# A change to a kernel

A Trainium2 kernel in raw Bass. Each change is traced through the code before it is run; then its result is given, and at the end why.

## The inputs

From the reference program:

~~~python
kernel_name = 'mk_recurrent_d1_jaxref_r8_9c4b99'
~~~

The reference program's inputs, by name, type and shape:

~~~text
L0_attn_u: float32 [2, 1024, 512]
L0_attn_Lambda_ri: float32 [64, 2]
L0_attn_p_ri: float32 [64, 2]
L0_attn_q_ri: float32 [64, 2]
L0_attn_Vc_ri: float32 [64, 64, 2]
L0_attn_Ct_ri: float32 [1, 64, 2]
L0_attn_Bp: float32 [64, 1]
L0_attn_D: float32 [1]
L0_attn_log_step: float32 [1]
L0_ffn_w1: float32 [1376, 512]
L0_ffn_w3: float32 [1376, 512]
L0_ffn_w2: float32 [512, 1376]
L0_ffn_lora_A1: float32 [16, 512]
L0_ffn_lora_B1: float32 [1376, 16]
L0_ffn_lora_A3: float32 [16, 512]
L0_ffn_lora_B3: float32 [1376, 16]
L0_ffn_lora_A2: float32 [16, 1376]
L0_ffn_lora_B2: float32 [512, 16]
~~~

## The kernel

This version passes the check below. Parts that the changes do not touch are left out, as marked.

~~~python
from contextlib import ExitStack
import numpy as np
import concourse.bass as bass
from concourse import mybir
ALU = mybir.AluOpType
ACT = mybir.ActivationFunctionType
AXIS = mybir.AxisListType
F32 = mybir.dt.float32
F32R = mybir.dt.float32r
P = 128
D = 512
HID = 1376
R = 16
LORA_SCALE = 2.0
ROWS = 2048
NS = 64
BLK = 512
NBLK = ROWS // BLK
RT = BLK // P
DC = D // P
HT = (HID + P - 1) // P
EPS = 1e-5
COS, MASK, SIGN, MINUS_HALF, EULER, MINUS_ONE, EPSILON, EYE = 0, 8, 10, 11, 13, 14, 18, 24
MINUS_LOG_STEP, TWO_OVER_STEP, MINUS_RE, MINUS_IM = 0, 1, 2, 3
def hs(j):
    return min(P, HID - j * P)
PAIRED_FROM = 3
def group(t):
    if t < PAIRED_FROM:
        return t, hs(t)
    t0 = t - (t - PAIRED_FROM) % 2
    return t0, hs(t0) + hs(t0 + 1)
def group_end(t):
    return t if t < PAIRED_FROM else group(t)[0] + 1
def part_chunks(t):
    if t < PAIRED_FROM:
        return range(DC)
    h = t - group(t)[0]
    return range(h * DC // 2, (h + 1) * DC // 2)
def part_cols(t):
    return len(part_chunks(t)) * group(t)[1]
LINE = 256
def tile_units(t0):
    return -(-group(t0)[1] * 4 // LINE) * LINE // 4
JOINT = HT - 2
LAST = HID - (HT - 1) * P
APART = P // 2
SHARED = LAST - APART
JOINT_COLS = 2 * group(JOINT)[1]
JOINT_HI = {1: 0, 3: P + LAST}
JOINT_GATE, JOINT_LAST, JOINT_UP = (0, 2 * P + 2 * P), (P, 3 * P + 2 * P), (2 * P, 4 * P + 2 * P)
JOINT_APART = 3 * P
def up_units():
    tail = np.arange(JOINT * P, HID)
    return np.concatenate([np.arange(JOINT * P), tail[P + APART:], tail[:P], tail[P:P + APART]])
def w13_starts():
    at, top = {}, 0
    for t0 in sorted({group(t)[0] for t in range(HT)}):
        if t0 == JOINT:
            at[1, t0] = top
            top += DC * 2 * JOINT_COLS * 4
            continue
        for kind in (1, 3):
            at[kind, t0] = top
            top += 2 * DC * tile_units(t0) * 4
    return at, top
W13_AT, W13_BYTES = w13_starts()
PART_AT = [sum(part_cols(u) for u in range(t)) for t in range(HT)]
EARLY_TILES, EARLY_UNITS = 2, slice(2 * P, 5 * P)
WIDE = EARLY_UNITS.stop - EARLY_UNITS.start
REST = HID - EARLY_UNITS.stop
EARLY_ST, EARLY_MV = 2 * D + EARLY_TILES * P, D + 2 * WIDE
LATE_ST, LATE_MV = HID - EARLY_TILES * P, 2 * REST
EARLY_COLS = EARLY_ST + EARLY_MV
LORA_COLS = EARLY_COLS + LATE_ST + LATE_MV
STACK_PARTS = ((0, EARLY_ST), (EARLY_ST, EARLY_COLS), (EARLY_COLS, EARLY_COLS + LATE_ST), (EARLY_COLS + LATE_ST, LORA_COLS))
def a_col(kind, n):
    if kind == 2:
        return 2 * D + n * P if n < EARLY_TILES else EARLY_COLS + (n - EARLY_TILES) * P
    return (0 if kind == 1 else D) + n * P
def b_col(kind, t0):
    if kind == 2:
        return EARLY_ST
    other = 0 if kind == 1 else 1
    if t0 * P < EARLY_UNITS.stop:
        return EARLY_ST + D + other * WIDE + t0 * P - EARLY_UNITS.start
    return EARLY_COLS + LATE_ST + other * REST + t0 * P - EARLY_UNITS.stop
FIRST_COLS = {1: 2 * D, 3: 2 * D + 2 * P}
LORA_FIRST = 2 * D + 4 * P
LANES_EARLY, LANES = EARLY_COLS * R // P, LORA_COLS * R // P
STACK = ((1, 0), (0, 1), (0, 0))
STACK_STEP = P // R
FACTORS_BY_DVE = 832
PLAIN = {1: 1, 3: 1, 2: -1}
A_FIRST = {1: 0, 3: D}
FOLD_FIRST = [(1, 0), (3, 0), (1, 1), (3, 1)]
def folds(place, j):
    if j == 0 or j == HT - 1:
        return []
    if j == 1:
        return {"gate": [(2, 0), (1, 2)], "up": [(3, 2), (1, 3)], "down": [(2, 1)]}[place]
    if j == 2:
        return {"gate": [(1, 4)], "up": [(3, 3), (3, 4)], "down": [(2, 2)]}[place]
    if place == "down":
        return [(2, j)] if j < HT - 2 else [(2, HT - 2), (2, HT - 1)]
    return [(1 if place == "gate" else 3, j + 2)] if j < HT - 2 else []
FOLDS = FOLD_FIRST + [f for j in range(HT) for p in ("gate", "up", "down") for f in folds(p, j)]
FOLD_NO = {f: n for n, f in enumerate(FOLDS)}
POOL_LO = [(1, 3), (3, 3), (3, 4)]
DVE_LO = [f for f in FOLDS if f not in POOL_LO]
NORM_AT_FIRST = {(HT - 1, "up"): (0,), (HT - 1, "down"): (1,), "out": (2, 3)}
SPLIT_AT_FIRST = {(HT - 1, "down"): (0,), "out": (1, 2, 3)}
NORM_AT = {(5, "down"): (0,), (6, "down"): (1,), (7, "down"): (2,), (8, "down"): (3,), "out": ()}
SPLIT_AT = {(6, "down"): (0,), (7, "down"): (1,), (8, "down"): (2,), (9, "down"): (3,), "out": ()}
MOMENTS_AT_FIRST = {(4, "down"): (0,), (5, "down"): (1,), (6, "down"): (2, 3)}
MOMENTS_AT = {(r, "down"): (r,) for r in range(RT)}
RECIPROCAL_AT = [(2, "down"), (3, "down")]
KAPPA_AT = (4, "down")
K_PRODUCTS_AT = {(7, "gate"): (0, 1, 2), (7, "up"): (3,)}
K_SUMS_AT = {(7, "up"): slice(0, 2), (8, "gate"): slice(2, 4)}
TOEPLITZ_AT, TOEPLITZ_LO_AT = (9, "down"), (10, "gate")
K_PARTS = D // P
MIX_AT = {(3, "gate"): (0,), (5, "gate"): (1,), (6, "gate"): (2,), (7, "gate"): (3,)}
PAIRS = ((0, 1), (0, 2), (1, 2))
PAIR_AT, PAIR_LO_AT = {(4, "gate"): 0, (5, "gate"): 1, (7, "gate"): 2}, {(4, "up"): 0, (5, "up"): 1, (7, "up"): 2}
PRODUCTS_AT = {2: ((0, 0), (1, 1)), 4: ((0, 1),), 5: ((2, 2),), 6: ((0, 2),)}
PRODUCTS = 5
def spare_uses():
    uses = [("fold", f) for f in FOLD_FIRST]
    for j in range(HT):
        for place in ("gate", "up", "down"):
            uses += [("fold", f) for f in folds(place, j)]
            if (j, place) == KAPPA_AT:
                uses.append(("kappa",))
    return uses
def spare_table():
    table, count = {}, [0, 0]
    for n, use in enumerate(spare_uses()):
        table[use] = (n % 2, count[n % 2])
        count[n % 2] += 1
    for c in (0, 1):
        table["conv", 0, c] = (c, count[c])
    return table
SPARE = spare_table()
def spare(b, use, first):
    if first:
        return SPARE[use]
    bank, n = SPARE["conv", 0, use[2]]
    return bank, n + b
def s4_constants():
    L = D
# ... lines 152 to 160 left out
    powers = np.tile([-0.5, -0.5, np.e, -1.0, -1.0, -1.0, -1.0, EPS, EPS], (P, 1))
# ... lines 162 to 168 left out
def build(nc, x, xT, w1, w3, w2, lora, lora_early, lora_late, s4_lanes, s4_vc, s4_bp, s4_scalars, trig, lanes, dft, outT):
    ctx = ExitStack()
    with ctx:
        base = (nc.sbuf_base + 63) // 64 * 64
        def at(name, shape, off, dt=F32):
            return nc.alloc_sbuf_tensor_at(name, shape, dt, offset=base + off)
        top = [0]
        def put(name, shape, dt=F32, line=32):
            off = (top[0] + line - 1) // line * line
            top[0] = off + int(np.prod(shape[1:])) * 4
            return at(name, shape, off, dt)
# ... lines 180 to 251 left out
        k_row = nc.dram_tensor("k_row", [1, P + D], F32, kind="Internal")
        k_dram = nc.dram_tensor("k_scratch", [P, P + D], F32, kind="Internal")
        coef_dram = nc.dram_tensor("coef_scratch", [D], F32, kind="Internal")
        scales_dram = nc.dram_tensor("scales_scratch", [2, BLK], F32, kind="Internal")
        def bank(name):
            return ctx.enter_context(nc.psum_tensor(name, [P, BLK], F32))
# ... lines 258 to 261 left out
        OUT_ORDER, LAST_ORDER = (3, 2, 1, 0), (3, 0, 1, 2)
        HALVES = (slice(0, BLK // 2), slice(BLK // 2, BLK))
        last_halves = (conv[LAST_ORDER[3]], f[LAST_ORDER[0]])
        def sem(name):
            return ctx.enter_context(nc.semaphore(name))
# ... lines 267 to 272 left out
        s4_in, trig_in, bvec_in, dft_in = sem("s4_in"), sem("trig_in"), sem("bvec_in"), sem("dft_in")
        res0_in, res_in = sem("res0_in"), sem("res_in")
        scale_rows_in, tz_in = sem("scale_rows_in"), sem("tz_in")
        out_done, scales_stored, k_stored = sem("out_done"), sem("scales_stored"), sem("k_stored")
        stats_done, stats_seen, moments_ready = sem("stats_done"), sem("stats_seen"), sem("moments_ready")
        eps_added, rstd_ready, shift_step, shift_ready = map(sem, ("eps_added", "rstd_ready", "shift_step", "shift_ready"))
        first_eps, first_rstd, first_shift = sem("first_eps"), sem("first_rstd"), sem("first_shift")
        half_set, factors_dve, factors_pool = sem("half_set"), sem("factors_dve"), sem("factors_pool")
        xn_ready, xt_turned = sem("xn_ready"), sem("xt_turned")
        scaled, normed = sem("scaled"), sem("normed")
        xhi_done, xlo_done = sem("xhi_done"), sem("xlo_done")
        fold_ready, fold_added, whi_done = sem("fold_ready"), sem("fold_added"), sem("whi_done")
        wlo_done, wlo_pool = sem("wlo_done"), sem("wlo_pool")
        spread_hi, spread_lo = sem("spread_hi"), sem("spread_lo")
        spare_free = [sem("spare_free0"), sem("spare_free1")]
        h1_ready, h3_ready, silu_done, g_done = map(sem, ("h1_ready", "h3_ready", "silu_done", "g_done"))
        ghi_done, glo_done, g_used = map(sem, ("ghi_done", "glo_done", "g_used"))
        shared_moved, apart_moved, ups_added = sem("shared_moved"), sem("apart_moved"), sem("ups_added")
        g_cleared, table_loaded = sem("g_cleared"), sem("table_loaded")
        conv_ready, f_ready, gate_done, conv_used, res_done = map(
            sem, ("conv_ready", "f_ready", "gate_done", "conv_used", "res_done"))
        small_ready, den_ready, mag_ready, inv_ready, res_ready = map(
            sem, ("small_ready", "den_ready", "mag_ready", "inv_ready", "res_ready"))
        v_ready, kappa_ready, kappa_copied, coef_ready = map(sem, ("v_ready", "kappa_ready", "kappa_copied", "coef_ready"))
        coef_stored, coef_row_in = sem("coef_stored"), sem("coef_row_in")
        k_products, k_summed, k_done, k_spread = map(sem, ("k_products", "k_summed", "k_done", "k_spread"))
        tz_hi, tz_lo = sem("tz_hi"), sem("tz_lo")
        s4_step = sem("s4_step")
        pads_cleared = sem("pads_cleared")
        tsum_added, tsum_hi, tsum_done = sem("tsum_added"), sem("tsum_hi"), sem("tsum_done")
        prod_ready, mix_step, mix_done = sem("prod_ready"), sem("mix_step"), sem("mix_done")
        pair_step, pair_cast, pair_ready = sem("pair_step"), sem("pair_cast"), sem("pair_ready")
        joint = w13[:, W13_AT[1, JOINT] // 4:W13_BYTES // 4].rearrange("p (c u) -> p c u", c=DC)
        def joint_lows(j):
            c0, c1 = part_chunks(j)[0], part_chunks(j)[-1] + 1
            n = SHARED + P
            return [(joint[:, c0:c1, JOINT_LAST[1] + LAST:JOINT_LAST[1] + LAST + n], slice(0, n),
                     joint[:, c0:c1, JOINT_HI[3]:JOINT_HI[3] + n]),
                    (joint[:, c0:c1, JOINT_APART + APART:JOINT_APART + P], slice(n, n + APART),
                     joint[:, c0:c1, JOINT_APART:JOINT_APART + APART])]
        def w13_tile(kind, j, hl):
            t0 = group(j)[0]
            if t0 == JOINT:
                s = (JOINT_GATE if kind == 1 else JOINT_UP)[hl]
                return joint[:, :, s:s + P]
            n = DC * tile_units(t0)
            s = W13_AT[kind, t0] // 4 + hl * n
            u = (j - t0) * P
            return w13[:, s:s + n].rearrange("p (c u) -> p c u", c=DC)[:, :, u:u + P]
        def folded(kind, j, hl):
            if kind == 2:
                return w2f[0:hs(j), j, hl, :]
            t0, units = group(j)
            chunks = part_chunks(j)
            if t0 == JOINT:
                s = JOINT_HI[kind] if hl == 0 else JOINT_GATE[1]
                return joint[:, chunks[0]:chunks[-1] + 1, s:s + units]
            n = DC * tile_units(t0)
            s = W13_AT[kind, t0] // 4 + hl * n
            return w13[:, s:s + n].rearrange("p (c u) -> p c u", c=DC)[:, chunks[0]:chunks[-1] + 1, 0:units]
        def raw_slot(kind, j):
            return (kind - 1) * 2 + j % 2
        def raw_tile(kind, j):
            s = raw_slot(kind, j)
            if kind == 2:
                return raw[0:hs(j), s, :]
            return raw[:, s, 0:part_cols(j)].rearrange("p (c u) -> p c u", u=group(j)[1])
        def fold_cols(kind, j):
            return D if kind == 2 else part_cols(j)
        def wait_split(eng, kind, j):
            if (kind, j) in POOL_LO:
                eng.wait_ge(wlo_pool, POOL_LO.index((kind, j)) + 1)
            else:
                eng.wait_ge(wlo_done, DVE_LO.index((kind, j)) + 1)
        def resid(par, c):
            return xres[:, bass.ds(par * half_res + c * BLK, BLK)]
        def stack_rows(n, part):
            cols = slice(*STACK_PARTS[part])
            return lst[n:P:STACK_STEP, cols].bitcast(F32).rearrange("r (k c) -> r k c", k=P // R)
        def spread_part(hl, part):
            c0, c1 = STACK_PARTS[part]
            return spread_hl[:, hl, c0 * R // P:c1 * R // P].bitcast(F32)
        def gate_last(n):
            return gate[:, n, :] if n < 2 else rows_next[:, n - 2, :]
        def row_tile(b, r):
            if isinstance(b, int) and b < 2:
                return (xn, rows_1)[b][:, r, :]
            return rows_next[:, r % 2, :]
        def wait_residual(eng, b):
            if isinstance(b, int) and b == 0:
                eng.wait_ge(res0_in, 16)
            else:
                eng.wait_ge(res_in, 16 * b)
        def wait_group(eng, kind, j):
            for t in range(group(j)[0], group_end(j) + 1):
                wait_split(eng, kind, t)
        block = ctx.enter_context(nc.Block())
        @block.sync
        def _(sync):
            def load_rows(b, pair):
                src = x[bass.ds(b * BLK, BLK), :].rearrange("(p r) d -> p r d", r=RT)[:, 2 * pair:2 * pair + 2, :]
                if isinstance(b, int) and b < 2:
                    dst = rows_1[:, 2 * pair:2 * pair + 2, :]
                else:
                    sync.wait_ge(stats_done, b * RT + 2 * pair)
                    dst = rows_next[:, :, :]
                sync.dma_start(dst, src).then_inc(rows_in[pair], 16)
            def store_scales(b):
                sync.wait_ge(shift_ready, b * (RT // 2))
                sync.dma_start(scales_dram[:, :].rearrange("k (p r) -> p k r", r=RT), scales[:, :, :]) \
                    .then_inc(scales_stored, 16)
            def spread_scales(b):
                sync.wait_ge(scales_stored, 16 * b)
                row = bass.AP(tensor=scales_dram, offset=0, ap=[[0, P], [BLK, 2], [1, BLK]])
                sync.dma_start(scale_rows[:, :, :], row).then_inc(scale_rows_in, 16)
            def load_raw(kind, j):
                if j >= 2:
                    wait_split(sync, kind, j - 2)
                if kind == 2:
                    src = w2[j * P:j * P + hs(j), :]
                else:
                    src = (w1 if kind == 1 else w3)[:, PART_AT[j]:PART_AT[j] + part_cols(j)]
                s = raw_slot(kind, j)
                dst = raw[0:hs(j), s, :] if kind == 2 else raw[:, s, 0:part_cols(j)]
                sync.dma_start(dst, src).then_inc(raw_in[s], 16)
            def load_residual(b, par):
                dst = xres[:, bass.ds(par * half_res, DC * BLK)].rearrange("p (c r) -> p c r", c=DC)
                src = xT[:, :, bass.ds(b * BLK, BLK)]
                sync.dma_start(dst, src).then_inc(res0_in if isinstance(b, int) and b == 0 else res_in, 16)
            def store(b, par):
                for n, c in enumerate(OUT_ORDER):
                    sync.wait_ge(res_done, b * DC + n + 1)
                    sync.dma_start(outT[c * P:(c + 1) * P, bass.ds(b * BLK, BLK)], resid(par, c)).then_inc(out_done, 16)
            def load_tile(r):
                sync.dma_start(xn[:, r, :], x[r * P:(r + 1) * P, :]).then_inc(x_in[r], 16)
            load_tile(0)
            sync.wait_ge(factors_dve, 1)
            sync.wait_ge(factors_pool, 1)
            sync.dma_start(lr[0:P:STACK_STEP, :], lora).then_inc(lora_in, 16)
            sync.dma_start(lane_c[:, :], lanes).then_inc(const_in, 16)
            load_raw(1, 0)
            load_tile(3)
            load_raw(3, 0)
            sync.dma_start(spread[:, 0:LANES_EARLY], lora_early).then_inc(spread_in, 16)
            for kind, j in FOLD_FIRST[2:] + [(2, 0)]:
                load_raw(kind, j)
            sync.dma_start(lane_d[:, :], s4_lanes).then_inc(s4_in, 16)
            sync.dma_start(scal[:, :], s4_scalars.to_broadcast([P, 2])).then_inc(s4_in, 16)
            sync.dma_start(bp_sb[:, :], s4_bp.to_broadcast([P, NS])).then_inc(bvec_in, 16)
            sync.dma_start(vc_sb[:, :, :], s4_vc).then_inc(bvec_in, 16)
            sync.dma_start(spread[:, LANES_EARLY:LANES], lora_late).then_inc(late_in, 16)
            sync.wait_ge(spread_lo, 1)
            sync.wait_ge(stack_cleared, 2)
            for n, (st, _) in enumerate(STACK):
                sync.dma_start(stack_rows(n, 0), spread_part(st, 0)).then_inc(early_st_in, 16)
            early = [(1, 2), (3, 2), (1, 3), (2, 1), (3, 3)]
            for kind, j in early[:2]:
                load_raw(kind, j)
            sync.dma_start(trig_sb[:, :, :].rearrange("p a l -> p (a l)"), trig.to_broadcast([P, 2 * D])) \
                .then_inc(trig_in, 16)
            for kind, j in early[2:]:
                load_raw(kind, j)
            later = [f_ for f_ in FOLDS[len(FOLD_FIRST):] if f_ not in early + [(2, 0)]]
            for kind, j in later[:6]:
                load_raw(kind, j)
            load_rows(1, 0)
            load_rows(1, 1)
            for kind, j in later[6:14]:
                load_raw(kind, j)
            sync.dma_start(dft_sb[:, :, :], dft).then_inc(dft_in, 16)
            for kind, j in later[14:17]:
                load_raw(kind, j)
            sync.wait_ge(xt_turned, RT)
            load_residual(1, 1)
            for kind, j in later[17:]:
                load_raw(kind, j)
            store_scales(1)
            sync.wait_ge(fold_ready, len(FOLDS))
            spread_scales(1)
            load_residual(0, 0)
            store(0, 0)
            with sync.Fori(1, NBLK - 1) as b:
                load_rows(b + 1, 0)
                sync.wait_ge(out_done, b * (DC * 16))
                load_residual(b + 1, (b + 1) % 2)
                load_rows(b + 1, 1)
                store_scales(b + 1)
                spread_scales(b + 1)
                store(b, b % 2)
            b, par = NBLK - 1, (NBLK - 1) % 2
            parts = [(c, slice(0, BLK)) for c in LAST_ORDER[:3]] + [(LAST_ORDER[3], cols) for cols in HALVES]
            for i, (c, cols) in enumerate(parts):
                sync.wait_ge(res_done, b * DC + i + 1)
                sync.dma_start(outT[c * P:(c + 1) * P, b * BLK + cols.start:b * BLK + cols.stop], resid(par, c)[:, cols]) \
                    .then_inc(out_done, 16)
            sync.wait_ge(out_done, (NBLK * DC + 1) * 16)
        @block.scalar
        def _(act):
            def fold_hi(kind, j):
                act.wait_ge(fold_added, FOLD_NO[kind, j] + 1)
                if (kind, j) == (1, rows_tile):
                    act.wait_ge(stats_done, 2 * RT)
                nc.scalar.copy(folded(kind, j, 0), raw_tile(kind, j)).then_inc(whi_done, 1)
            def rows_hi(r):
                act.wait_ge(xt_turned, r + 1)
                nc.scalar.copy(xt[:, 0, 0, :, r * P:(r + 1) * P],
                               f[r][:, :].rearrange("p (c u) -> p c u", c=DC)).then_inc(xhi_done, 1)
            def next_hi(b, c, par):
                act.wait_ge(normed, (b - 1) * DC + c + 1)
                nc.scalar.copy(xt[:, par, 0, c, :], xnt[:, par, 1, c, :]).then_inc(xhi_done, 1)
            def hidden(b, j):
                t = b * HT + j
                act.wait_ge(h1_ready, t + 1)
                if not (isinstance(b, int) and t == 0):
                    act.wait_ge(glo_done, t)
                if j == HT - 1:
                    nc.scalar.activation(g[0:LAST, :], h1[0:LAST, :], ACT.Silu).then_inc(silu_done, 1)
                    if not isinstance(b, int) or b > 0:
                        act.wait_ge(g_done, b * HT)
                    nc.scalar.copy(ups[APART:LAST, :], h1[LAST:P, :]).then_inc(shared_moved, 1)
                    return
                nc.scalar.activation(g[:, :], h1[:, :], ACT.Silu).then_inc(silu_done, 1)
            def move_apart(b):
                act.wait_ge(h3_ready, b * HT + HT)
                nc.scalar.copy(ups[0:APART, :], h3[APART:P, :]).then_inc(apart_moved, 1)
            def hidden_hi(b, j):
                t = b * HT + j
                if j == HT - 1:
                    move_apart(b)
                act.wait_ge(g_done, t + 1)
                if j > 0:
                    act.wait_ge(g_used, b * (HT - 1) + j)
                elif not isinstance(b, int) or b > 0:
                    act.wait_ge(f_ready, b * DC)
                nc.scalar.copy(ghl[:, 0, :], g[:, :]).then_inc(ghi_done, 1)
            def spread_cast(landed, lanes_):
                act.wait_ge(landed, 16)
                nc.scalar.copy(spread_hl[:, 0, lanes_], spread[:, lanes_]).then_inc(spread_hi, 1)
            def rows_norm(r):
                act.wait_ge(first_shift, r + 1)
                nc.scalar.activation(xn[:, r, :], xn[:, r, :], ACT.Identity, bias=scales[:, 1, r:r + 1],
                                     scale=scales[:, 0, r:r + 1]).then_inc(xn_ready, 1)
            def last_gate(b):
                act.wait_ge(res_done, b * DC)
                for n, c in enumerate(LAST_ORDER):
                    act.wait_ge(f_ready, b * DC + n + 1)
                    nc.scalar.activation(gate_last(n), f[c][:, :], ACT.Silu).then_inc(gate_done, 1)
            def out_gate(b):
                for n, c in enumerate(OUT_ORDER):
                    e = b * DC + n
                    act.wait_ge(f_ready, e + 1)
                    if n >= 2 or not isinstance(b, int) or b > 0:
                        act.wait_ge(res_done, e - 1)
                    nc.scalar.activation(gate[:, n % 2, :], f[c][:, :], ACT.Silu).then_inc(gate_done, 1)
            def pair_high(b, k):
                act.wait_ge(pair_step, 9 * b - 9 + 3 * k + 3)
                nc.scalar.copy(pair_hi[:, :], pair_f[:, :]).then_inc(pair_cast, 1)
            def mid_gate(b):
                for n, c in enumerate(OUT_ORDER):
                    e = b * DC + n
                    act.wait_ge(f_ready, e + 1)
                    act.wait_ge(res_done, e - 1)
                    nc.scalar.activation(scale_rows[:, n % 2, :], f[c][:, :], ACT.Silu).then_inc(gate_done, 1)
            def body(b, par_next, first, last):
                mid = not first and not last
                norm_at = NORM_AT_FIRST if first else NORM_AT
                for j in range(HT):
                    for place in ("gate", "up", "down"):
                        if place == "gate" and not (first and j == 0):
                            hidden(b, j)
                        if mid and (j, place) in PAIR_AT:
                            if PAIR_AT[j, place] == 0:
                                act.wait_ge(tsum_done, 2)
# ... lines 546 to 551 left out
                        for c in () if last else norm_at.get((j, place), ()):
                            next_hi(b + 1, c, par_next)
                        if first and (j, place) == (1, "gate"):
                            act.wait_ge(trig_in, 16)
                            act.wait_ge(small_ready, 1)
                            for out, trig_row, n in ((den_re, 1, MINUS_RE), (den_im, 1, MINUS_IM), (res, 0, TWO_OVER_STEP)):
                                nc.scalar.activation(out[:, :], trig_sb[:, trig_row, :], ACT.Identity,
                                                     scale=small[:, n:n + 1]).then_inc(den_ready, 1)
                        if first and (j, place) == KAPPA_AT:
                            act.wait_ge(kappa_ready, 1)
                            nc.scalar.copy(kap[:, :, :], sp[SPARE[("kappa",)][0]][:, 0:32].rearrange("p (c k) -> p c k", c=4)) \
                                .then_inc(kappa_copied, 1)
                            act.wait_ge(kappa_copied, 1)
                            act.sem_inc(spare_free[SPARE[("kappa",)][0]], 1)
                        if first and (j, place) == TOEPLITZ_AT:
                            act.wait_ge(tz_in, 16)
                            nc.scalar.copy(tzs[:, 0, :], tz[:, :]).then_inc(tz_hi, 1)
# ... lines 569 to 604 left out
        def _(dve):
# ... lines 606 to 619 left out
            def fold_lo(kind, j):
                if (kind, j) in POOL_LO:
                    return
                dve.wait_ge(whi_done, FOLD_NO[kind, j] + 1)
                if kind == 3 and j >= JOINT:
                    for part, (low, units, high) in enumerate(joint_lows(j)):
                        ins = nc.vector.tensor_tensor(low, raw_tile(kind, j)[:, :, units], high.bitcast(F32), ALU.subtract)
                    ins.then_inc(wlo_done, 1)
                    return
                nc.vector.tensor_tensor(folded(kind, j, 1), raw_tile(kind, j), folded(kind, j, 0).bitcast(F32),
                                        ALU.subtract).then_inc(wlo_done, 1)
            def rows_moments(b, r):
                i = b * RT + r
                if isinstance(b, int) and b == 0:
                    dve.wait_ge(x_in[r], 16)
                else:
                    dve.wait_ge(rows_in[r // 2], 16 * b)
                nc.vector.bn_stats(stats[:, r % 2, :], row_tile(b, r)).then_inc(stats_done, 1)
                dve.wait_ge(stats_done, i + 1)
                dve.sem_inc(stats_seen, 1)
                nc.vector.bn_aggr(moments[:, r, :], stats[:, r % 2, :]).then_inc(moments_ready, 1)
            def rows_first(r):
                rows_moments(0, r)
                dve.wait_ge(moments_ready, r + 1)
                nc.vector.tensor_scalar(scales[:, 0, r:r + 1], moments[:, r, 1:2], EPS, None, ALU.add).then_inc(first_eps, 1)
            def rows_lo(r):
                dve.wait_ge(xhi_done, r + 1)
                nc.vector.tensor_tensor(xt[:, 0, 1, :, r * P:(r + 1) * P],
                                        f[r][:, :].rearrange("p (c u) -> p c u", c=DC),
                                        xt[:, 0, 0, :, r * P:(r + 1) * P].bitcast(F32),
                                        ALU.subtract).then_inc(xlo_done, 1)
            def spread_rest(n, lanes_):
                dve.wait_ge(spread_hi, n)
                nc.vector.tensor_tensor(spread_hl[:, 1, lanes_], spread[:, lanes_], spread_hl[:, 0, lanes_].bitcast(F32),
                                        ALU.subtract).then_inc(spread_lo, 1)
            def next_shift(b, c, par):
                dve.wait_ge(scaled, (b - 1) * DC + c + 1)
                part = xnt[:, par, 1, c, :]
                nc.vector.tensor_tensor(part, part, scale_rows[:, 1, :], ALU.add).then_inc(normed, 1)
            def next_lo(b, c, par):
                dve.wait_ge(xhi_done, b * DC + c + 1)
                nc.vector.tensor_tensor(xt[:, par, 1, c, :], xnt[:, par, 1, c, :],
                                        xt[:, par, 0, c, :].bitcast(F32), ALU.subtract).then_inc(xlo_done, 1)
            def hidden_mul(b, j):
                t = b * HT + j
                dve.wait_ge(silu_done, t + 1)
                dve.wait_ge(h3_ready, t + 1)
                if j == HT - 1:
                    dve.wait_ge(shared_moved, b + 1)
                    dve.wait_ge(apart_moved, b + 1)
                    nc.vector.tensor_tensor(ups[0:APART, :], ups[0:APART, :], h3[0:APART, :], ALU.add).then_inc(ups_added, 1)
                    dve.wait_ge(ups_added, b + 1)
                    nc.vector.tensor_tensor(g[0:LAST, :], g[0:LAST, :], ups[:, :], ALU.mult).then_inc(g_done, 1)
                    return
                nc.vector.tensor_tensor(g[:, :], g[:, :], h3[:, :], ALU.mult).then_inc(g_done, 1)
            def hidden_lo(b, j):
                t = b * HT + j
                dve.wait_ge(ghi_done, t + 1)
                nc.vector.tensor_tensor(ghl[:, 1, :], g[:, :], ghl[:, 0, :].bitcast(F32),
                                        ALU.subtract).then_inc(glo_done, 1)
            def last_sum(b, par):
                steps = [(n, conv[c], slice(0, BLK)) for n, c in enumerate(LAST_ORDER[:3])]
                steps += [(3, out, cols) for out, cols in zip(last_halves, HALVES)]
                wait_residual(dve, b)
                for i, (n, out, cols) in enumerate(steps):
                    part = gate_last(n)[:, cols]
                    dve.wait_ge(gate_done, b * DC + n + 1)
                    dve.wait_ge(conv_ready, DC + i + 1)
                    nc.vector.tensor_tensor(part, part, out[:, cols], ALU.mult).then_inc(conv_used, 1)
                    dve.wait_ge(conv_used, b * DC + i + 1)
                    sum_ = resid(par, LAST_ORDER[n])[:, cols]
                    nc.vector.tensor_tensor(sum_, sum_, part, ALU.add).then_inc(res_done, 1)
            def pair_sum(b, par, k):
                lo, hi = [[xt[:, par, hl, c, :].bitcast(F32) for c in PAIRS[k]] for hl in (1, 0)]
                n = 9 * b - 9 + 3 * k
                whole = pair_f[:, :]
                nc.vector.tensor_tensor(whole, lo[0], lo[1], ALU.add).then_inc(pair_step, 1)
                dve.wait_ge(pair_step, n + 1)
                nc.vector.tensor_tensor(whole, whole, hi[0], ALU.add).then_inc(pair_step, 1)
                dve.wait_ge(pair_step, n + 2)
                nc.vector.tensor_tensor(whole, whole, hi[1], ALU.add).then_inc(pair_step, 1)
            def pair_low(b, k):
                dve.wait_ge(pair_cast, 3 * b - 3 + k + 1)
                nc.vector.tensor_tensor(pair_lo[:, :], pair_f[:, :], pair_hi[:, :].bitcast(F32), ALU.subtract) \
                    .then_inc(pair_ready, 1)
# ... lines 705 to 725 left out
            def mid_sum(b, par):
# ... lines 727 to 729 left out
                sums = {3: less, 2: y2, 1: y1, 0: sp[0][:, :]}
                for n, c in enumerate(OUT_ORDER):
                    e = b * DC + n
                    part = scale_rows[:, n % 2, :]
# ... lines 734 to 736 left out
                    if c < 2:
                        dve.sem_inc(spare_free[c], 1)
                    nc.vector.tensor_tensor(resid(par, c), resid(par, c), part, ALU.add).then_inc(res_done, 1)
            def out_sum(b, par):
                for n, c in enumerate(OUT_ORDER):
                    e = b * DC + n
                    dve.wait_ge(gate_done, e + 1)
# ... lines 744 to 749 left out
                    wait_residual(dve, b)
                    nc.vector.tensor_tensor(resid(par, c), resid(par, c), gate[:, n % 2, :], ALU.add) \
                        .then_inc(res_done, 1)
            def body(b, par, par_next, first, last):
                norm_at = NORM_AT_FIRST if first else NORM_AT
                split_at = SPLIT_AT_FIRST if first else SPLIT_AT
                moments_at = MOMENTS_AT_FIRST if first else MOMENTS_AT
                mid = not first and not last
                late = []
                for j in range(HT):
                    for place in ("gate", "up", "down"):
                        if mid:
                            for stage in MIX_AT.get((j, place), ()):
                                mix(b, stage)
                            if (j, place) in PAIR_AT:
                                pair_sum(b, par, PAIR_AT[j, place])
                        if place == "up" and not (first and j == 0):
                            hidden_mul(b, j)
                        if first:
# ... lines 769 to 775 left out
                            late = now[-1:]
                        if first and (j, place) in K_SUMS_AT:
                            parts = K_SUMS_AT[j, place]
                            dve.wait_ge(k_products, parts.stop)
                            nc.vector.tensor_reduce(kcol[:, parts], dft_sb[:, parts, :], AXIS.X, ALU.add).then_inc(k_summed, 1)
                        if first and (j, place) in K_PRODUCTS_AT:
                            dve.wait_ge(dft_in, 16)
                            dve.wait_ge(coef_row_in, 16)
# ... lines 784 to 786 left out
                        if place == "up":
                            hidden_lo(b, j)
                        if mid and (j, place) in PAIR_LO_AT:
                            pair_low(b, PAIR_LO_AT[j, place])
                        if first and (j, place) in RECIPROCAL_AT:
                            n = RECIPROCAL_AT.index((j, place))
                            dve.wait_ge(mag_ready, 1)
# ... lines 794 to 799 left out
                        for r in () if last else moments_at.get((j, place), ()):
                            rows_moments(b + 1, r)
                        if first and (j, place) == TOEPLITZ_LO_AT:
                            dve.wait_ge(tz_hi, 1)
                            nc.vector.tensor_tensor(tzs[:, 1, :], tz[:, :], tzs[:, 0, :].bitcast(F32), ALU.subtract) \
# ... lines 805 to 841 left out
        def _(pe):
            def take(b, use, first):
                bk, n = spare(b, use, first)
                if not isinstance(n, int) or n > 0:
                    pe.wait_ge(spare_free[bk], n)
                return sp[bk]
            def fold(kind, j):
# ... lines 849 to 859 left out
                else:
                    t0, units = group(j)
                    for n, c in enumerate(part_chunks(j)):
                        a, bc = (A_FIRST[kind] + c * P, FIRST_COLS[kind] + t0 * P) if plain else (a_col(kind, c), b_col(kind, t0))
                        mm = pe.matmul(bankt[:, n * units:(n + 1) * units], fac[:, a:a + P], fac[:, bc:bc + units],
                                       start=True, stop=True)
                mm.then_inc(fold_ready, 1)
            def turn_rows(r):
                pe.wait_ge(xn_ready, r + 1)
                for c in range(DC):
                    mm = pe.transpose(f[r][:, c * P:(c + 1) * P], xn[:, r, c * P:(c + 1) * P], lane_c[:, EYE:EYE + P])
                mm.then_inc(xt_turned, 1)
            def three(out, w, m, start, stop):
                pe.matmul(out, w[1], m[0], start=start, stop=False)
                pe.matmul(out, w[0], m[1], start=False, stop=False)
                return pe.matmul(out, w[0], m[0], start=False, stop=stop)
            def hidden(b, par, j, kind, out, rows=slice(0, BLK)):
                for c in range(DC):
                    if j == 0 and kind == 1 and not (isinstance(b, int) and b == 0):
                        pe.wait_ge(xlo_done, b * DC + c + 1)
                    mm = three(out[:, rows], [w13_tile(kind, j, hl)[:, c, :] for hl in (0, 1)],
                               [xt[:, par, hl, c, rows] for hl in (0, 1)], c == 0, c == DC - 1)
                return mm
            def hidden_last(b, par):
                for c in range(DC):
                    mm = three(h1[:, :], [joint[:, c, s:s + P] for s in JOINT_LAST],
                               [xt[:, par, hl, c, :] for hl in (0, 1)], c == 0, c == DC - 1)
                mm.then_inc(h1_ready, 1)
            def hidden_apart(b, par):
                for c in range(DC):
                    for hl in (1, 0):
                        mm = pe.matmul(h3[:, :], joint[:, c, JOINT_APART:JOINT_APART + P], xt[:, par, hl, c, :],
                                       start=(c == 0 and hl == 1), stop=(c == DC - 1 and hl == 0))
                mm.then_inc(h3_ready, 1)
            def keep_busy(n):
                for _ in range(n):
                    pe.matmul(h1[:, 0:P], g[:, 0:P], g[:, 0:P], start=True, stop=True)
# ... lines 897 to 924 left out
            def down_wait(b, j):
                t = b * HT + j
                pe.wait_ge(ghi_done, t + 1)
                pe.wait_ge(glo_done, t + 1)
                if j == 0 and (not isinstance(b, int) or b > 0):
                    pe.wait_ge(gate_done, b * DC)
            def down_chunk(j, c):
                return three(f[c][:, :], [w2f[:, j, hl, c * P:(c + 1) * P] for hl in (0, 1)],
                             [ghl[:, hl, :] for hl in (0, 1)], j == 0, j == HT - 1)
            def down(b, j):
                down_wait(b, j)
                for c in range(DC):
                    mm = down_chunk(j, c)
                mm.then_inc(g_used, 1)
# ... lines 939 to 952 left out
            def lag(d):
                return [tzs[:, hl, d * P:(d + 1) * P] for hl in (0, 1)]
            def single(b, par, d, out):
                return three(out, lag(d), [xt[:, par, hl, d, :] for hl in (0, 1)], True, True)
            def paired(b, k, out, start, stop):
                pe.wait_ge(pair_ready, 3 * b - 3 + k + 1)
                t = [t12_hi[:, :], t12_lo[:, :]] if k == 2 else [tsum[:, hl, k, :] for hl in (0, 1)]
                return three(out, t, [pair_hi[:, :], pair_lo[:, :]], start, stop)
# ... lines 961 to 975 left out
            def last_product(b, par):
                pe.wait_ge(mix_done, PRODUCTS * b - PRODUCTS + 4)
                three(sp[1][:, :], lag(3), [xt[:, par, hl, 0, :] for hl in (0, 1)], True, False)
                three(sp[1][:, :], lag(0), [xt[:, par, hl, 3, :] for hl in (0, 1)], False, False)
                paired(b, 2, sp[1][:, :], False, True).then_inc(prod_ready, 1)
            def convolve_halves(b, par, c_out):
                pe.wait_ge(g_done, b * HT + HT)
                pe.wait_ge(gate_done, b * DC + 1)
                for out, cols in zip(last_halves, HALVES):
                    for c in range(c_out + 1):
                        s = (c_out - c) * P
                        mm = three(out[:, cols], [tzs[:, hl, s:s + P] for hl in (0, 1)],
                                   [xt[:, par, hl, c, cols] for hl in (0, 1)], c == 0, c == c_out)
                    mm.then_inc(conv_ready, 1)
            def extras(j, place):
                for kind, t in folds(place, j):
                    fold(kind, t)
                if (j, place) == KAPPA_AT:
                    bankt = take(0, ("kappa",), True)
                    pe.wait_ge(res_ready, 2)
                    pe.wait_ge(v_ready, 1)
                    for c in range(4):
                        mm = pe.matmul(bankt[:, 8 * c:8 * c + 8], res[:, c * P:(c + 1) * P], vmat[:, :],
                                       start=True, stop=True)
                    mm.then_inc(kappa_ready, 1)
            def body(b, par, first, last):
                if first:
                    start()
                for j in range(1 if first else 0, HT):
                    t = b * HT + j
                    if first:
                        wait_group(pe, 1, j)
                    if j > 0:
                        pe.wait_ge(silu_done, t)
                    else:
                        pe.wait_ge(conv_used, 1)
                    if j == HT - 1:
                        hidden_last(b, par)
                    else:
                        hidden(b, par, j, 1, h1).then_inc(h1_ready, 1)
                    if first:
                        extras(j, "gate")
                    if first:
                        wait_group(pe, 3, j)
                    if j > 0:
                        pe.wait_ge(g_done, t)
                    else:
                        pe.wait_ge(conv_used, 2)
                    if j == HT - 1:
                        hidden_apart(b, par)
                    else:
                        hidden(b, par, j, 3, h3).then_inc(h3_ready, 1)
                    if first:
                        extras(j, "up")
                    if j > 0:
                        if first:
                            wait_split(pe, 2, j - 1)
                        down(b, j - 1)
                    if first:
                        extras(j, "down")
                    elif not last:
                        products(b, par, j)
                if first:
                    pe.wait_ge(tz_lo, 1)
                    wait_split(pe, 2, HT - 1)
                    pe.wait_ge(pads_cleared, 1)
                if last:
                    convolve(b, par, LAST_ORDER[0], first)
                    down_wait(b, HT - 1)
                    for c in LAST_ORDER:
                        down_chunk(HT - 1, c).then_inc(f_ready, 1)
                    for c in LAST_ORDER[1:3]:
                        convolve(b, par, c, first)
                    convolve_halves(b, par, LAST_ORDER[3])
                    return
                if not first:
                    last_product(b, par)
                    down_wait(b, HT - 1)
                    for c in OUT_ORDER:
                        down_chunk(HT - 1, c).then_inc(f_ready, 1)
                    return
                for n, c in enumerate(OUT_ORDER):
                    if n < DC - 1:
                        convolve(b, par, c, first)
                    if n == 0:
                        down_wait(b, HT - 1)
                    down_chunk(HT - 1, c).then_inc(f_ready, 1)
                    if n == DC - 1:
                        convolve(b, par, c, first)
            body(0, 0, True, False)
            with pe.Fori(1, NBLK - 1) as b:
                body(b, b % 2, False, False)
            body(NBLK - 1, (NBLK - 1) % 2, False, True)
        @block.gpsimd
        def _(pool):
            steps = [0]
            def then(ins):
                steps[0] += 1
                ins.then_inc(s4_step, 1)
                pool.wait_ge(s4_step, steps[0])
            def ts(out, a, scalar, op):
                return nc.gpsimd.tensor_scalar(out, a, scalar, None, op)
            def tt(out, a, c, op):
                return nc.gpsimd.tensor_tensor(out, a, c, op)
            def rows_rstd(b, r):
                two, n = slice(r, r + 2), (b - 1) * (RT // 2) + r // 2 + 1
                pool.wait_ge(moments_ready, b * RT + r + 2)
                tt(scales[:, 0, two], moments[:, two, 1], lane_c[:, EPSILON:EPSILON + 2], ALU.add).then_inc(eps_added, 1)
                pool.wait_ge(eps_added, n)
                tt(scales[:, 0, two], scales[:, 0, two], lane_c[:, MINUS_HALF:MINUS_HALF + 2], ALU.pow) \
                    .then_inc(rstd_ready, 1)
                pool.wait_ge(rstd_ready, n)
                tt(scales[:, 1, two], moments[:, two, 0], scales[:, 0, two], ALU.mult).then_inc(shift_step, 1)
                pool.wait_ge(shift_step, n)
                tt(scales[:, 1, two], scales[:, 1, two], lane_c[:, MINUS_ONE:MINUS_ONE + 2], ALU.mult) \
                    .then_inc(shift_ready, 1)
            def next_scale(b, par):
                pool.wait_ge(scale_rows_in, 16 * b)
                pool.wait_ge(res_in, 16 * b)
                for c in range(DC):
                    tt(xnt[:, par, 1, c, :], resid(par, c), scale_rows[:, 0, :], ALU.mult).then_inc(scaled, 1)
            nc.gpsimd.memset(g[:, 0:P], 0.0).then_inc(g_cleared, 1)
            pool.wait_ge(g_cleared, 1)
            nc.gpsimd.memset(lr[:, FACTORS_BY_DVE:LORA_FIRST], 0.0).then_inc(factors_pool, 1)
            pool.wait_ge(factors_pool, 1)
            nc.gpsimd.memset(lst[:, EARLY_COLS:LORA_COLS].bitcast(F32), 0.0).then_inc(stack_cleared, 1)
            nc.gpsimd.memset(half[:, :], -0.5).then_inc(half_set, 1)
            pool.wait_ge(half_set, 1)
            for r in range(RT):
                pool.wait_ge(first_eps, r + 1)
                tt(scales[:, 0, r:r + 1], scales[:, 0, r:r + 1], half[:, :], ALU.pow).then_inc(first_rstd, 1)
                pool.wait_ge(first_rstd, r + 1)
                nc.gpsimd.tensor_scalar(scales[:, 1, r:r + 1], moments[:, r, 0:1], scales[:, 0, r:r + 1], -1.0,
                                        ALU.mult, ALU.mult).then_inc(first_shift, 1)
                pool.wait_ge(first_shift, r + 1)
            pool.wait_ge(const_in, 16)
            def fold_lo(kind, j):
                pool.wait_ge(whi_done, FOLD_NO[kind, j] + 1)
                tt(folded(kind, j, 1), raw_tile(kind, j), folded(kind, j, 0).bitcast(F32), ALU.subtract) \
                    .then_inc(wlo_pool, 1)
                pool.wait_ge(wlo_pool, POOL_LO.index((kind, j)) + 1)
            pool.wait_ge(spread_lo, 1)
            pool.wait_ge(stack_cleared, 2)
            for n, (_, mv) in enumerate(STACK):
                pool.dma_start(stack_rows(n, 1), spread_part(mv, 1)).then_inc(early_mv_in, 16)
            pool.wait_ge(s4_in, 16 * 2)
            then(ts(small[:, MINUS_LOG_STEP:MINUS_LOG_STEP + 1], scal[:, 1:2], -1.0, ALU.mult))
            then(tt(small[:, TWO_OVER_STEP:TWO_OVER_STEP + 1], lane_c[:, EULER:EULER + 1],
                    small[:, MINUS_LOG_STEP:MINUS_LOG_STEP + 1], ALU.pow))
            then(ts(small[:, TWO_OVER_STEP:TWO_OVER_STEP + 1], small[:, TWO_OVER_STEP:TWO_OVER_STEP + 1], 2.0, ALU.mult))
            then(ts(small[:, MINUS_RE:MINUS_IM + 1], lane_d[:, 0:2], -1.0, ALU.mult))
            pool.sem_inc(small_ready, 1)
            pool.wait_ge(spread_lo, 2)
            for n, (st, mv) in enumerate(STACK):
                pool.dma_start(stack_rows(n, 2), spread_part(st, 2)).then_inc(late_stack_in, 16)
                pool.dma_start(stack_rows(n, 3), spread_part(mv, 3)).then_inc(late_stack_in, 16)
            then(ts(vtmp[:, 0:1], lane_d[:, 3:4], lane_c[:, SIGN:SIGN + 1], ALU.mult))
            then(ts(vtmp[:, 1:2], lane_d[:, 5:6], lane_c[:, SIGN:SIGN + 1], ALU.mult))
            pool.wait_ge(bvec_in, 32)
            for c in range(2):
                then(tt(bprod[:, c, :], vc_sb[:, c, :], bp_sb[:, :], ALU.mult))
            n = NS // 2
            while n > 1:
                then(tt(bprod[:, :, 0:n], bprod[:, :, 0:n], bprod[:, :, n:2 * n], ALU.add))
                n //= 2
            then(tt(bvec[:, :], bprod[:, :, 0], bprod[:, :, 1], ALU.add))
            pool.wait_ge(den_ready, 3)
            then(tt(den_im[:, :], den_im[:, :], res[:, :], ALU.add))
            then(tt(mag[:, :], den_re[:, :], den_re[:, :], ALU.mult))
            then(tt(res[:, :], den_im[:, :], den_im[:, :], ALU.mult))
            tt(mag[:, :], mag[:, :], res[:, :], ALU.add).then_inc(mag_ready, 1)
            for kind, j in POOL_LO:
                fold_lo(kind, j)
            v = vmat[:, :].rearrange("p (k r) -> p k r", r=2)
            for ui, (ua, ub) in enumerate([(lane_d[:, 4:5], vtmp[:, 1:2]), (lane_d[:, 2:3], vtmp[:, 0:1])]):
                for wi, (wre, wim) in enumerate([(bvec[:, 0:1], bvec[:, 1:2]), (lane_d[:, 6:7], lane_d[:, 7:8])]):
                    k = 2 * ui + wi
                    then(tt(vtmp[:, 4:5], ua, wre, ALU.mult))
                    then(tt(vtmp[:, 5:6], ub, wim, ALU.mult))
                    then(tt(v[:, k, 0:1], vtmp[:, 4:5], vtmp[:, 5:6], ALU.add))
                    then(tt(vtmp[:, 6:7], ua, wim, ALU.mult))
                    then(tt(vtmp[:, 7:8], ub, wre, ALU.mult))
                    then(tt(v[:, k, 1:2], vtmp[:, 6:7], vtmp[:, 7:8], ALU.subtract))
            ts(vmat[:, :], vmat[:, :], lane_c[:, SIGN:SIGN + 1], ALU.mult).then_inc(v_ready, 1)
            pool.wait_ge(v_ready, 1)
            then(nc.gpsimd.memset(zeros[:, :], 0.0))
            pool.dma_start(k_row[:, 0:P], zeros[:, :]).then_inc(k_stored, 16)
            pool.wait_ge(inv_ready, len(RECIPROCAL_AT))
            tt(res[0:NS, :], den_re[0:NS, :], mag[0:NS, :], ALU.mult).then_inc(res_ready, 1)
            pool.wait_ge(res_ready, 1)
            tt(res[NS:P, :], den_im[NS:P, :], mag[NS:P, :], ALU.mult).then_inc(res_ready, 1)
            pool.wait_ge(res_ready, 2)
            pool.wait_ge(kappa_copied, 1)
            k00, k01, k10, k11 = [kap[:, :, 2 * k:2 * k + 2] for k in range(4)]
            k10_turned = kap[:, :, 5:3:-1]
            cosl = lane_c[:, COS:COS + 8].rearrange("p (c r) -> p c r", r=2)
            top, den_, u, w, out = [cplx[:, i, :, :] for i in range(5)]
            re, im = (lambda z: z[:, :, 0]), (lambda z: z[:, :, 1])
            then(tt(u, k01, k10, ALU.mult))
            then(tt(w, k01, k10_turned, ALU.mult))
            then(tt(re(top), re(u), im(u), ALU.subtract))
            then(tt(im(top), re(w), im(w), ALU.add))
            then(tt(top, top, cosl, ALU.mult))
            then(tt(den_, k11, cosl, ALU.mult))
            then(ts(re(den_), re(den_), 1.0, ALU.add))
            then(tt(u, den_, den_, ALU.mult))
            then(tt(norm[:, :], re(u), im(u), ALU.add))
            then(tt(norm[:, :], norm[:, :], lane_c[:, MINUS_ONE:MINUS_ONE + 4], ALU.pow))
            then(tt(re(den_), re(den_), norm[:, :], ALU.mult))
# ... lines 1185 to 1231 left out
def kernel(L0_attn_u, L0_attn_Lambda_ri, L0_attn_p_ri, L0_attn_q_ri, L0_attn_Vc_ri, L0_attn_Ct_ri, L0_attn_Bp,
# ... lines 1233 to 1239 left out
    def turned_tiles(w):
        wt = _np.asarray(w).T.reshape(DC, P, HID)
        parts = [wt[part_chunks(t)[0]:part_chunks(t)[-1] + 1, :, group(t)[0] * P:group(t)[0] * P + group(t)[1]]
                 for t in range(HT)]
        return _np.concatenate([p_.transpose(1, 0, 2).reshape(P, -1) for p_ in parts], axis=1)
# ... lines 1245 to 1263 left out
    arrays = {
        "x": c(x), "xT": c(x.T.reshape(DC, P, ROWS).transpose(1, 0, 2)),
        "w1": c(turned_tiles(L0_ffn_w1)), "w3": c(turned_tiles(_np.asarray(L0_ffn_w3)[up])), "w2": c(_np.asarray(L0_ffn_w2).T),
        "lora": _np.concatenate([a1, a3, b1.T[:, :2 * P], b3.T[:, :2 * P]], axis=1),
# ... lines 1268 to 1274 left out
    args = [nc.dram_tensor(f"{k}_dram", a.shape, _mybir.dt.from_np(a.dtype), kind="ExternalInput").ap()
            for k, a in arrays.items()]
    args.append(nc.dram_tensor("outT_dram", (D, ROWS), F32, kind="ExternalOutput").ap())
# ... lines 1278 to 1281 left out
~~~

## The check

Each version is built for the chip and then run in the instruction-level simulator with its race detector on. The run must end, and the outputs must be finite and agree with the reference within bounds. A version can fail by a data race, a semaphore race, a deadlock, NaN or inf, wrong values, a read of memory that it has not written, or a refusal by the build. The simulator fills memory that was never written with NaN and refuses most reads of bytes that still belong to an earlier tile.

## Change 1, to the kernel above

~~~diff
--- before.py
+++ after.py
@@ -362,7 +362,7 @@
             if isinstance(b, int) and b == 0:
                 eng.wait_ge(res0_in, 16)
             else:
-                eng.wait_ge(res_in, 16 * b)
+                eng.wait_ge(res_in, 16 * b + 16 * (DC - 1))
         def wait_group(eng, kind, j):
             for t in range(group(j)[0], group_end(j) + 1):
                 wait_split(eng, kind, t)
@@ -399,6 +399,8 @@
                 dst = xres[:, bass.ds(par * half_res, DC * BLK)].rearrange("p (c r) -> p c r", c=DC)
                 src = xT[:, :, bass.ds(b * BLK, BLK)]
                 sync.dma_start(dst, src).then_inc(res0_in if isinstance(b, int) and b == 0 else res_in, 16)
+            def load_residual_part(c):
+                sync.dma_start(resid(1, c), xT[:, c, BLK:2 * BLK]).then_inc(res_in, 16)
             def store(b, par):
                 for n, c in enumerate(OUT_ORDER):
                     sync.wait_ge(res_done, b * DC + n + 1)
@@ -443,9 +445,10 @@
             for kind, j in later[14:17]:
                 load_raw(kind, j)
             sync.wait_ge(xt_turned, RT)
-            load_residual(1, 1)
-            for kind, j in later[17:]:
+            for n, (kind, j) in enumerate(later[17:]):
                 load_raw(kind, j)
+                if n < DC:
+                    load_residual_part(n)
             store_scales(1)
             sync.wait_ge(fold_ready, len(FOLDS))
             spread_scales(1)
@@ -1091,7 +1094,7 @@
                     .then_inc(shift_ready, 1)
             def next_scale(b, par):
                 pool.wait_ge(scale_rows_in, 16 * b)
-                pool.wait_ge(res_in, 16 * b)
+                pool.wait_ge(res_in, 16 * b + 16 * (DC - 1))
                 for c in range(DC):
                     tt(xnt[:, par, 1, c, :], resid(par, c), scale_rows[:, 0, :], ALU.mult).then_inc(scaled, 1)
             nc.gpsimd.memset(g[:, 0:P], 0.0).then_inc(g_cleared, 1)
~~~

### Trace

1. Hunks in order.
- `wait_residual`: the `res_in` target for a nonzero block becomes `16 * b + 16 * (DC - 1)`, that is 16b + 48.
- New `load_residual_part(c)`: sync DMA of `xT[:, c, BLK:2 * BLK]` into `resid(1, c)`, +16 on `res_in`.
- Sync prologue: `load_residual(1, 1)` goes; parts are interleaved with the first raw loads of `later[17:]`, guarded by `n < DC`.
- `next_scale`: the same new target on Pool.

2. Are there really four parts? HT = 11, so `FOLDS` must hold 33 entries. Kind 1: tiles 0,1 first, 2 and 3 at j=1, 4 at j=2, 5..10 at j=3..8. Kind 3 likewise reaches 11. Kind 2: 0,1,2, then 3..8, then 9 and 10 at j=9. After `FOLD_FIRST`, 29 remain; removing the five of `early` and `(2, 0)` leaves 23. `later[17:]` has 6 entries, so n = 0..5 and parts 0,1,2,3 are issued. All six raw loads still occur.

3. Counts on `res_in`. Block 1 brings 4 × 16 = 64. The Fori runs b = 1, 2 and calls `load_residual(b + 1, ...)`: totals 80 and 96. Targets: b=1 gives 16+48 = 64, b=2 gives 80, b=3 gives 96. All are reachable and exact. Block 0 uses `res0_in` still, through its own branch.

4. Shapes and addresses. `resid(1, c)` is `xres` from `half_res + c * 512`, 512 columns. The old load viewed `ds(half_res, DC * BLK)` as (c r) with r = 512, so chunk c lands at the same columns. The source `xT` is [128, 4, 2048], and columns 512..1023 are block 1. Both sides are [128, 512] F32, a legal plain HWDGE copy without a cast. The four parts cover the whole half, disjointly.

5. Can a shared semaphore be met by partial completions? The Trainium skill's DMA page warns that DMAs in flight on one semaphore can fill each other's counts. A wait at 64 needs all four parts if no fifth DMA is in flight. The fifth is `load_residual(2, 0)`, after `sync.wait_ge(out_done, b * (DC * 16))` = 64. That needs block 0's stores, hence `res_done` from `out_sum(0)`, hence `gate_done` from ACT. ACT's first body runs `next_hi(1, 0)` at tile 10 "up", waiting on `normed`; `next_shift` waits on `scaled`; Pool increments it only after `res_in` 64. So the first wait has been met before the fifth DMA issues. `wait_residual` for b=1 on DVE comes later, after block 1's sums begin, with 64 already landed.

6. Next trip: DMA for block 3 waits for `out_done` 128, so block 1 is stored; block 1's body contains `next_hi(2, ...)` at (5,"down"), behind Pool's wait for 80. The same chain holds for the second count. At block 3, 96 is the final total, and nothing else increments.

7. `mid_sum` is partly left out, so its residual wait is not printed. Suppose it did not use the helper: would reading `resid(par, c)` be unordered? Block 2's residual has already passed Pool's 80 wait, then `scaled`, then DVE's `next_shift`, in the preceding body. The data are landed either way.

8. Does moving the loads later overwrite something live? The old load stood just after `sync.wait_ge(xt_turned, RT)`; the new ones stand after the same wait on the same sequencer. The wait was kept. The allocation is left out, but any earlier content released by `xt_turned` remains released. An earlier-used neighbour only gains time.

9. Does the delay create a cycle? Each part follows a `load_raw` that may block in `wait_split(sync, kind, j - 2)`. Those splits come from folds and DVE/Pool subtraction in body 0. The printed consumer, `next_scale(1)`, first waits `scale_rows_in` 16. That comes from `spread_scales(1)`, already placed after every raw load and `sync.wait_ge(fold_ready, len(FOLDS))`. Thus every printed `res_in` waiter for block 1 already lay behind the whole raw sequence, and no new circular wait appears.

10. Expressions in the loops: `16 * b + 48` with a loop value has the form of existing ones such as `9 * b - 9 + 3 * k + 3`. `DC` is global and visible in both places. The loop's `n` and `kind, j` disturb no later line.

11. Weighing: counts match for blocks 1, 2 and 3, the destination is unchanged, and no earlier consumer exists in print. The riskiest new access is Pool's read of `resid(1, c)` after four DMAs on one semaphore; `pool.wait_ge(res_in, 16 * b + 16 * (DC - 1))` at 64 closes it, with the fifth DMA held by `out_done`. The forecast is a pass.

Verdict before the run: it passes the check (chance of passing: 92 in 100).

### Result

The version passed the check. It also gave the right result on a Trainium2 chip.

## Why change 1 passed

A near version deadlocked:

~~~text
DeadlockException: Deadlock detected!
simulate(): machine quiescent with 27 timeline(s) still parked — deadlock:
  core 0 I-1186: parked on SemWait { wait: SyncWait { sync_type: semaphore, id: 146, ant_name: Some("scaled"), wait_mode: sem_ge_imm, wait_value: Some(1), wait_reg: None }, receive_overhead_ns: 7 }
  core 0 I-199: parked on SemWait { wait: SyncWait { sync_type: semaphore, id: 175, ant_name: Some("res_done"), wait_mode: sem_ge_imm, wait_value: Some(1), wait_reg: None }, receive_overhead_ns: 0 }
[cut]
~~~

From that version to this one:

~~~diff
--- before.py
+++ after.py
@@ -448,6 +448,6 @@
             for n, (kind, j) in enumerate(later[17:]):
                 load_raw(kind, j)
-                if n % 2 == 0 and n < 2 * DC:
-                    load_residual_part(n // 2)
+                if n < DC:
+                    load_residual_part(n)
             store_scales(1)
             sync.wait_ge(fold_ready, len(FOLDS))
~~~

The version could most easily have broken on the number of residual parts issued. `FOLDS` has 33 entries, of which 23 remain in `later`, so `later[17:]` holds 6. With `if n < DC:` the loop issues parts 0, 1, 2 and 3, and `res_in` reaches 64. That equals `16 * b + 16 * (DC - 1)` at b = 1, the target of Pool's `next_scale`. The later whole loads bring it to 80 and 96, the targets for blocks 2 and 3.

The near version tested `n % 2 == 0 and n < 2 * DC`, which over n = 0..5 is true only at 0, 2 and 4. Three parts give 48, so a wait for 64 is never met. Its message fits: one timeline is parked on `scaled` at 1, which Pool increments only after that wait, and another on `res_done` at 1, the first wait of `store(0, 0)`. The Pool wait itself is likely in the cut part.

The deciding rule comes from the code: the increments issued must add up to the awaited value. The skill's DMA page warns about DMAs in flight that share a semaphore. It is met here because all four parts are needed for 64, and the fifth load stands behind `sync.wait_ge(out_done, b * (DC * 16))`.

The trace in hindsight. The forecast was right. Step 2 decided it: six entries in `later[17:]` and four parts issued, which step 3 turned into 64, 80 and 96. Step 5 rests partly on left-out lines, since where ACT calls `out_gate` and where DVE calls `next_shift` are not printed. Step 7 supposes how `mid_sum` waits, and step 8 does not know what shares memory with `xres`. The simulator's pass settles these doubts for the simulator, and the correct chip result adds one run without wrong values. The near version's deadlock confirms that the count of parts is what matters.

To carry over. When one DMA is split into parts issued inside another loop under a guard, count that loop's real trips and the trips the guard admits, then compare the total of increments with every changed wait.
